# Filler matmuls on the tensor engine ahead of early-phase stages (query, turn_x, scores, turn_e, turn_r), counted by a table

A Trainium2 kernel in raw Bass, reviewed for correctness before it was run.

## The reference

~~~python
import numpy as np
import jax
import jax.numpy as jnp
def _softmax(x, axis=-1):
    return jax.nn.softmax(x, axis=axis)
def _gelu(x):
    return jax.nn.gelu(x, approximate=True)
def _silu(x):
    return jax.nn.silu(x)
def _sigmoid(x):
    return jax.nn.sigmoid(x)
def _layernorm(x, axis=-1, eps=1e-05):
    m = jnp.mean(x, axis=axis, keepdims=True)
    v = jnp.var(x, axis=axis, keepdims=True)
    return (x - m) / jnp.sqrt(v + eps)
def _scatter_add(tgt, idx, src, axis=0):
    return tgt.at[idx].add(src)
def _segment_sum(src, seg, n):
    return jax.ops.segment_sum(src, seg, n)
kernel_name = 'mk_xattn_ffn_d2_seqx_r8_17aa67'
def setup_inputs(seed: int=0):
    np.random.seed(seed)
    _w = jnp.asarray
    def _rec_inputs():
        import jax
        import jax.numpy as jnp
        _rk = jax.random.key(seed)
        x = -0.0002928 + 1 * jax.random.normal(jax.random.fold_in(_rk, 1), (128, 64, 128), jnp.float32)
        _lenS = 64 - jax.random.randint(jax.random.fold_in(_rk, 7), (128,), 0, max(1, 64 // 4) + 1, jnp.int32)
        _lenS2 = 64 - jax.random.randint(jax.random.fold_in(_rk, 8), (128,), 0, max(1, 64 // 4) + 1, jnp.int32)
        _ctx_1024P = jax.random.normal(jax.random.fold_in(_rk, 11), (128, 16, 128), jnp.float32)
        _ctx_1024c = jax.random.dirichlet(jax.random.fold_in(_rk, 511), 0.3 * jnp.ones((16,), jnp.float32), (128, 64))
        _ctx_1024t = jnp.einsum('bsk,bkd->bsd', _ctx_1024c, _ctx_1024P)
        _ctx_1024t = _ctx_1024t * jax.lax.rsqrt(jnp.mean(jnp.square(_ctx_1024t)) + 1e-12) * 0.953939
        ctx_1024 = -1.39393e-06 + 0.999914 * (_ctx_1024t + 0.3 * jax.random.normal(jax.random.fold_in(_rk, 611), (128, 64, 128), jnp.float32))
        return (x, ctx_1024)
    x, ctx_1024 = _rec_inputs()
    def _L0_xattn_setup():
        import jax, jax.numpy as jnp
        import numpy as np
        H = 16
        key = jax.random.key(seed)
        ks = jax.random.split(key, 11)
        B, S, D = (2, 256, 128)
        sc = 0.02
        return {'q_in': jax.random.normal(ks[0], (B, S, D), jnp.float32), 'k_in': jax.random.normal(ks[1], (B, S, D), jnp.float32), 'v_in': jax.random.normal(ks[2], (B, S, D), jnp.float32), 'Wq': jax.random.normal(ks[3], (D, D), jnp.float32) * sc, 'bq': jax.random.normal(ks[4], (D,), jnp.float32) * sc, 'Wk': jax.random.normal(ks[5], (D, D), jnp.float32) * sc, 'bk': jax.random.normal(ks[6], (D,), jnp.float32) * sc, 'Wv': jax.random.normal(ks[7], (D, D), jnp.float32) * sc, 'bv': jax.random.normal(ks[8], (D,), jnp.float32) * sc, 'Wo': jax.random.normal(ks[9], (D, D), jnp.float32) * sc, 'bo': jax.random.normal(ks[10], (D,), jnp.float32) * sc}
    _L0_xattn_all = _L0_xattn_setup()
    _L0_xattn_in = {k: v for k, v in _L0_xattn_all.items() if k in ('Wq', 'bq', 'Wk', 'bk', 'Wv', 'bv', 'Wo', 'bo')}
    del _L0_xattn_all
    def _L0_ffn_setup():
        import jax, jax.numpy as jnp
        import numpy as np
        D_MODEL = 128
        N_EXPERTS = 8
        TOP_K = 2
        key = jax.random.key(seed)
        ks = jax.random.split(key, 8)
        d, e = (D_MODEL, N_EXPERTS)
        s = 1.0 / np.sqrt(d)
        return {'x': jax.random.normal(ks[0], (4, 256, d), dtype=jnp.float32), 'W_gate': jax.random.uniform(ks[1], (d, e), jnp.float32, -s, s), 'b_gate': jax.random.uniform(ks[2], (e,), jnp.float32, -s, s), 'W1': jax.random.uniform(ks[3], (e, d, d), jnp.float32, -s, s), 'b1': jax.random.uniform(ks[4], (e, d), jnp.float32, -s, s), 'W2': jax.random.uniform(ks[5], (e, d, d), jnp.float32, -s, s), 'b2': jax.random.uniform(ks[6], (e, d), jnp.float32, -s, s)}
    _L0_ffn_all = _L0_ffn_setup()
    _L0_ffn_in = {k: v for k, v in _L0_ffn_all.items() if k in ('W_gate', 'b_gate', 'W1', 'b1', 'W2', 'b2')}
    del _L0_ffn_all
    def _L1_xattn_setup():
        import jax, jax.numpy as jnp
        import numpy as np
        D_MODEL = 128
        NUM_HEADS = 16
        HEAD_DIM = D_MODEL // NUM_HEADS
        B, S = (2, 256)
        def _xavier(key, shape, fan_in, fan_out):
            a = jnp.sqrt(6.0 / (fan_in + fan_out)).astype(jnp.float32)
            return jax.random.uniform(key, shape, jnp.float32, -a, a)
        key = jax.random.key(seed)
        ks = jax.random.split(key, 7)
        Q = jax.random.normal(ks[0], (B, S, D_MODEL), jnp.float32)
        K = jax.random.normal(ks[1], (B, S, D_MODEL), jnp.float32)
        V = jax.random.normal(ks[2], (B, S, D_MODEL), jnp.float32)
        Wq = _xavier(ks[3], (NUM_HEADS, D_MODEL, HEAD_DIM), D_MODEL, HEAD_DIM)
        Wk = _xavier(ks[4], (NUM_HEADS, D_MODEL, HEAD_DIM), D_MODEL, HEAD_DIM)
        Wv = _xavier(ks[5], (NUM_HEADS, D_MODEL, HEAD_DIM), D_MODEL, HEAD_DIM)
        Wd = _xavier(ks[6], (D_MODEL, D_MODEL), D_MODEL, D_MODEL)
        return {'Q': Q, 'K': K, 'V': V, 'Wq': Wq, 'Wk': Wk, 'Wv': Wv, 'Wd': Wd}
    _L1_xattn_all = _L1_xattn_setup()
    _L1_xattn_in = {k: v for k, v in _L1_xattn_all.items() if k in ('Wq', 'Wk', 'Wv', 'Wd')}
    del _L1_xattn_all
    def _L1_ffn_setup():
        import jax, jax.numpy as jnp
        import numpy as np
        from jax import lax
        T, B, I, M, O = (32, 64, 128, 128, 128)
        def _xavier(key, shape):
            fan_out, fan_in = shape
            limit = float(np.sqrt(6.0 / (fan_in + fan_out)))
            return jax.random.uniform(key, shape, jnp.float32, -limit, limit)
        key = jax.random.key(seed)
        ks = jax.random.split(key, 9)
        x = jax.random.normal(ks[0], (T, B, I), jnp.float32)
        return {'x': x, 'wf': _xavier(ks[1], (M, I)), 'uf': _xavier(ks[2], (M, M)), 'bf': jnp.zeros((M,), jnp.float32), 'wi': _xavier(ks[3], (M, I)), 'ui': _xavier(ks[4], (M, M)), 'bi': jnp.zeros((M,), jnp.float32), 'wc': _xavier(ks[5], (M, I)), 'uc': _xavier(ks[6], (M, M)), 'bc': jnp.zeros((M,), jnp.float32), 'wo': _xavier(ks[7], (O, I)), 'uo': _xavier(ks[8], (O, M)), 'bo': jnp.zeros((O,), jnp.float32), 'in_c': jnp.zeros((M,), jnp.float32)}
    _L1_ffn_all = _L1_ffn_setup()
    _L1_ffn_in = {k: v for k, v in _L1_ffn_all.items() if k in ('wf', 'uf', 'bf', 'wi', 'ui', 'bi', 'wc', 'uc', 'bc', 'wo', 'uo', 'bo', 'in_c')}
    del _L1_ffn_all
    return {'x': x, 'ctx_1024': ctx_1024, 'L0_xattn_Wq': _L0_xattn_in['Wq'], 'L0_xattn_bq': _L0_xattn_in['bq'], 'L0_xattn_Wk': _L0_xattn_in['Wk'], 'L0_xattn_bk': _L0_xattn_in['bk'], 'L0_xattn_Wv': _L0_xattn_in['Wv'], 'L0_xattn_bv': _L0_xattn_in['bv'], 'L0_xattn_Wo': _L0_xattn_in['Wo'], 'L0_xattn_bo': _L0_xattn_in['bo'], 'L0_ffn_W_gate': _L0_ffn_in['W_gate'], 'L0_ffn_b_gate': _L0_ffn_in['b_gate'], 'L0_ffn_W1': _L0_ffn_in['W1'], 'L0_ffn_b1': _L0_ffn_in['b1'], 'L0_ffn_W2': _L0_ffn_in['W2'], 'L0_ffn_b2': _L0_ffn_in['b2'], 'L1_xattn_Wq': _L1_xattn_in['Wq'], 'L1_xattn_Wk': _L1_xattn_in['Wk'], 'L1_xattn_Wv': _L1_xattn_in['Wv'], 'L1_xattn_Wd': _L1_xattn_in['Wd'], 'L1_ffn_wf': _L1_ffn_in['wf'], 'L1_ffn_uf': _L1_ffn_in['uf'], 'L1_ffn_bf': _L1_ffn_in['bf'], 'L1_ffn_wi': _L1_ffn_in['wi'], 'L1_ffn_ui': _L1_ffn_in['ui'], 'L1_ffn_bi': _L1_ffn_in['bi'], 'L1_ffn_wc': _L1_ffn_in['wc'], 'L1_ffn_uc': _L1_ffn_in['uc'], 'L1_ffn_bc': _L1_ffn_in['bc'], 'L1_ffn_wo': _L1_ffn_in['wo'], 'L1_ffn_uo': _L1_ffn_in['uo'], 'L1_ffn_bo': _L1_ffn_in['bo'], 'L1_ffn_in_c': _L1_ffn_in['in_c']}
def reference(x, ctx_1024, L0_xattn_Wq, L0_xattn_bq, L0_xattn_Wk, L0_xattn_bk, L0_xattn_Wv, L0_xattn_bv, L0_xattn_Wo, L0_xattn_bo, L0_ffn_W_gate, L0_ffn_b_gate, L0_ffn_W1, L0_ffn_b1, L0_ffn_W2, L0_ffn_b2, L1_xattn_Wq, L1_xattn_Wk, L1_xattn_Wv, L1_xattn_Wd, L1_ffn_wf, L1_ffn_uf, L1_ffn_bf, L1_ffn_wi, L1_ffn_ui, L1_ffn_bi, L1_ffn_wc, L1_ffn_uc, L1_ffn_bc, L1_ffn_wo, L1_ffn_uo, L1_ffn_bo, L1_ffn_in_c):
    import jax
    import jax.numpy as jnp
    def _L0_xattn_ref(q_in, k_in, v_in, Wq, bq, Wk, bk, Wv, bv, Wo, bo):
        import jax, jax.numpy as jnp
        import numpy as np
        H = 16
        B, S, D = q_in.shape
        hd = D // H
        q = q_in @ Wq.T + bq
        k = k_in @ Wk.T + bk
        v = v_in @ Wv.T + bv
        q = q.reshape(B, S, H, hd).transpose(0, 2, 1, 3)
        k = k.reshape(B, S, H, hd).transpose(0, 2, 1, 3)
        v = v.reshape(B, S, H, hd).transpose(0, 2, 1, 3)
        scores = jnp.einsum('bhqd,bhkd->bhqk', q, k) / jnp.sqrt(jnp.float32(hd))
        probs = jax.nn.softmax(scores, axis=-1)
        attn = jnp.einsum('bhqk,bhkd->bhqd', probs, v)
        concat = attn.transpose(0, 2, 1, 3).reshape(B, S, D)
        return concat @ Wo.T + bo
    def _L0_ffn_ref(x, W_gate, b_gate, W1, b1, W2, b2):
        import jax, jax.numpy as jnp
        import numpy as np
        D_MODEL = 128
        N_EXPERTS = 8
        TOP_K = 2
        B, T, d = x.shape
        xf = x.reshape(-1, d)
        scores = xf @ W_gate + b_gate
        topk_val, topk_idx = jax.lax.top_k(scores, TOP_K)
        onehot = jax.nn.one_hot(topk_idx, N_EXPERTS, dtype=xf.dtype)
        w = jnp.einsum('nk,nke->ne', topk_val, onehot)
        h = jax.nn.relu(jnp.einsum('nd,edh->neh', xf, W1) + b1)
        y = jnp.einsum('neh,ehd->ned', h, W2) + b2
        out = jnp.einsum('ned,ne->nd', y, w)
        return out.reshape(B, T, d)
    def _L1_xattn_ref(Q, K, V, Wq, Wk, Wv, Wd):
        import jax, jax.numpy as jnp
        import numpy as np
        D_MODEL = 128
        NUM_HEADS = 16
        HEAD_DIM = D_MODEL // NUM_HEADS
        B, S = (2, 256)
        def _xavier(key, shape, fan_in, fan_out):
            a = jnp.sqrt(6.0 / (fan_in + fan_out)).astype(jnp.float32)
            return jax.random.uniform(key, shape, jnp.float32, -a, a)
        q = jnp.einsum('bsd,hdk->bhsk', Q, Wq)
        k = jnp.einsum('btd,hdk->bhtk', K, Wk)
        v = jnp.einsum('btd,hdk->bhtk', V, Wv)
        scale = 1.0 / jnp.sqrt(jnp.asarray(HEAD_DIM, q.dtype))
        scores = jnp.einsum('bhsk,bhtk->bhst', q, k) * scale
        attn = jax.nn.softmax(scores, axis=-1)
        ctx = jnp.einsum('bhst,bhtk->bhsk', attn, v)
        concat = jnp.transpose(ctx, (0, 2, 1, 3)).reshape(ctx.shape[0], ctx.shape[2], -1)
        out = jnp.einsum('bsd,ed->bse', concat, Wd)
        return out
    def _L1_ffn_ref(x, wf, uf, bf, wi, ui, bi, wc, uc, bc, wo, uo, bo, in_c):
        import jax, jax.numpy as jnp
        import numpy as np
        from jax import lax
        T, B, I, M, O = (32, 64, 128, 128, 128)
        def _xavier(key, shape):
            fan_out, fan_in = shape
            limit = float(np.sqrt(6.0 / (fan_in + fan_out)))
            return jax.random.uniform(key, shape, jnp.float32, -limit, limit)
        batch = x.shape[1]
        c0 = jnp.broadcast_to(in_c, (batch, in_c.shape[0]))
        def step(c, xt):
            ft = jax.nn.sigmoid(xt @ wf.T + c @ uf.T + bf)
            it = jax.nn.sigmoid(xt @ wi.T + c @ ui.T + bi)
            gt = jnp.tanh(xt @ wc.T + c @ uc.T + bc)
            c = ft * c + it * gt
            return (c, None)
        c_final, _ = lax.scan(step, c0, x)
        h = jnp.tanh(jnp.einsum('tbi,oi->tbo', x, wo) + c_final @ uo.T + bo)
        return h
    x = x + _L0_xattn_ref(_layernorm(x, axis=-1), ctx_1024, ctx_1024, L0_xattn_Wq, L0_xattn_bq, L0_xattn_Wk, L0_xattn_bk, L0_xattn_Wv, L0_xattn_bv, L0_xattn_Wo, L0_xattn_bo)
    x = x + _L0_ffn_ref(_layernorm(x, axis=-1), L0_ffn_W_gate, L0_ffn_b_gate, L0_ffn_W1, L0_ffn_b1, L0_ffn_W2, L0_ffn_b2)
    x = x + _L1_xattn_ref(_layernorm(x, axis=-1), ctx_1024, ctx_1024, L1_xattn_Wq, L1_xattn_Wk, L1_xattn_Wv, L1_xattn_Wd)
    x = x + _L1_ffn_ref(_layernorm(x, axis=-1), L1_ffn_wf, L1_ffn_uf, L1_ffn_bf, L1_ffn_wi, L1_ffn_ui, L1_ffn_bi, L1_ffn_wc, L1_ffn_uc, L1_ffn_bc, L1_ffn_wo, L1_ffn_uo, L1_ffn_bo, L1_ffn_in_c)
    return x
_drawn_inputs = setup_inputs
def setup_inputs(seed=0):
    import zlib
    import numpy as np
    out = dict(_drawn_inputs(seed))
    spreads = {'L1_ffn_bf': (0.0, 0.8),
     'L1_ffn_bi': (0.0, 0.8),
     'L1_ffn_bc': (0.0, 0.1),
     'L1_ffn_bo': (0.0, 0.1),
     'L1_ffn_in_c': (0.0, 0.8)}
    factors = {'L0_xattn_Wq': 8.0,
     'L0_xattn_bq': 25.209,
     'L0_xattn_Wk': 8.0,
     'L0_xattn_bk': 64.0,
     'L0_xattn_bv': 4.286}
    for name, (base, spread) in spreads.items():
        noise = np.random.default_rng([zlib.crc32(name.encode()), seed]).standard_normal(out[name].shape)
        drawn = base * np.exp(spread * noise) if base else spread * noise
        out[name] = jnp.asarray(drawn.astype(out[name].dtype))
    for name, factor in factors.items():
        out[name] = (out[name] * factor).astype(out[name].dtype)
    return out
~~~

## The kernel before

This version passed the check below.

Parts that the change does not touch are left out, as marked.

~~~python
from contextlib import ExitStack
import numpy as np
import concourse.bass as bass
from concourse import mybir
P = 128
NT = 64
H = 16
E = 8
EPS = 1e-5
SCALE = 1.0 / float(np.sqrt(8.0))
F32 = mybir.dt.float32
BF16 = mybir.dt.bfloat16
U32 = mybir.dt.uint32
ALU = mybir.AluOpType
ACT = mybir.ActivationFunctionType
AX = mybir.AxisListType
LOADS = [1, 1, 2, 4, 8, 8, 8, 8, 8, 8, 8]
RING = 16
PIECES = 72
TAIL = [("dve", 0, 2), ("pe", 36, 4), ("pool", 2, 4), ("pe", 40, 4), ("pool", 6, 4), ("pe", 44, 4), ("dve", 30, 2),
        ("pool", 10, 4), ("pe", 48, 4), ("pool", 14, 4), ("dve", 32, 2), ("pe", 52, 4), ("pool", 18, 4),
        ("pe", 56, 4), ("pool", 22, 4), ("pe", 60, 4), ("pool", 26, 4), ("dve", 34, 2)]
SIDE = [k for k, part in enumerate(TAIL) if part[0] != "pe"]
MINE = [k for k, part in enumerate(TAIL) if part[0] == "pe"]
NW, EARLY = 9, 5
WARM = 4
WK, WK1, WV, WV1 = range(4)
WF, WI, UC, UO, UF, UI, WC, WX = range(8)
BQ, BK, B1, BF, BI, BC, CI = 0, 1, 2, 10, 11, 12, 13
WIDTHS = [512, 161, 656, 1024, 1024, 256, 1152]
L1, L2, L3 = 5, 8, 13
LAG = {"sA": 2, "pv": 5, "yb": 3, "y0": 3, "e3": 4, "wx0": 10, "turnx": 1, "e1": 4, "p": 5, "e0": 4, "wx1": 4,
       "y1": 3, "e2": 4, "gate": 1, "q": 2, "rt": 4, "turnw": 2, "h0": 2, "sB": 2, "S": 2, "h1": 2, "xin": 1,
       "kv": 1, "re1": 3, "sc": 1, "kvc": 2, "ex0": 3, "gA": 2, "ET3": 4, "xT": 1, "ET1": 4, "wd": 4, "xo1": 4,
       "ET0": 4, "ex1": 3, "ex2": 3, "ET2": 4, "qc": 2, "rT": 4, "weT": 2, "xo0": 10, "gB": 2, "ex3": 3, "re0": 2,
       "st2": 4, "st13": 6, "ag": 1, "uB": 3, "mx1": 3, "mx0": 3, "mx2": 3, "sb1": 3, "gidx": 2, "sb0": 3, "sb2": 3,
       "aT": 5, "c0": 3, "sm": 4, "mx3": 3, "c1": 3, "sb3": 3, "c2": 3, "rc": 4, "c3": 3, "xa": 5, "c4": 3, "uA": 2,
       "c5": 3, "st0": 0, "c6": 3, "gsc": 1, "c7": 3, "c8": 3, "gtop": 1, "gw": 2, "km0": 2, "km1": 2, "wep": 2,
       "hv0": 3, "xb": 3, "vm1": 3, "pw": 0, "hv1": 3}
OFF = (0, L1, L2, L3)
STARTS = (0, 15, 72)
FIRST, LAST = STARTS[0], 80
OUT = NT + 9
SPAN = {"C": (0, NT), "N": (0, NT + L3), "A": (0, NT + L2), "F": (L1, NT), "Z": (L3, NT),
        "W0": (OUT - LAG["wx0"], (NW + 1) // 2), "W1": (OUT - LAG["wx1"], NW // 2)}
USES = [[("pv", "aT", 5, "A", 1, 1), ("y0", "acc", 3, "F", 8, 5), ("e3", "ET3", 4, "A", 1, 1),
         ("q", "qT", 2, "A", 1, 1), ("yb", "acc", 3, "F", 8, 1), ("turnx", "xT", 1, "N", 1, 1),
         ("p", "xa", 5, "A", 1, 1), ("e0", "ET0", 4, "A", 1, 1), ("wx0", "xo0", 10, "W0", 1, 1),
         ("y1", "xm", 3, "F", 1, 1), ("e2", "ET2", 4, "A", 1, 1), ("gate", "sc", 1, "F", 1, 1),
         ("e1", "ET1", 4, "A", 1, 1), ("turnw", "weT", 2, "F", 1, 1), ("rt", "rT", 4, "A", 1, 1),
         ("h0", "hT0", 2, "F", 1, 1), ("wx1", "xo1", 4, "W1", 1, 1), ("S0", "D0", 2, "A", 1, 1),
         ("S1", "D1", 2, "A", 1, 1), ("S2", "D2", 2, "A", 1, 1), ("S3", "D3", 2, "A", 1, 1),
         ("h1", "hT1", 2, "F", 1, 1), ("kv", "kvc", 1, "C", 1, 1)],
        [("pv", "aT", 5, "A", 1, 1), ("yb", "acc", 3, "F", 8, 1), ("y0", "acc", 3, "F", 8, 5),
         ("e3", "ET3", 4, "A", 1, 1), ("wx0", "xo0", 10, "W0", 1, 1), ("turnx", "xT", 1, "N", 1, 1),
         ("e1", "ET1", 4, "A", 1, 1), ("p", "xa", 5, "A", 1, 1), ("e0", "ET0", 4, "A", 1, 1),
         ("wx1", "xo1", 4, "W1", 1, 1), ("y1", "xm", 3, "F", 1, 1), ("e2", "ET2", 4, "A", 1, 1),
         ("gate", "sc", 1, "F", 1, 1), ("q", "qT", 2, "A", 1, 1), ("rt", "rT", 4, "A", 1, 1),
         ("turnw", "weT", 2, "F", 1, 1), ("h0", "hT0", 2, "F", 1, 1), ("S0", "D0", 2, "A", 1, 1),
         ("S1", "D1", 2, "A", 1, 1), ("S2", "D2", 2, "A", 1, 1), ("S3", "D3", 2, "A", 1, 1),
         ("h1", "hT1", 2, "F", 1, 1), ("kv", "kvc", 1, "C", 1, 1)],
        [("turnw", "weT", 2, "F", 1, 1), ("gate", "sc", 1, "F", 1, 1), ("h0", "hT0", 2, "F", 1, 1),
         ("e1", "ET1", 4, "A", 1, 1), ("p", "xa", 5, "A", 1, 1), ("turnx", "xT", 1, "N", 1, 1),
         ("y1", "xm", 3, "F", 1, 1), ("y0", "acc", 3, "F", 8, 5), ("wx1", "xo1", 4, "W1", 1, 1),
         ("e0", "ET0", 4, "A", 1, 1), ("q", "qT", 2, "A", 1, 1), ("kv", "kvc", 1, "C", 1, 1),
         ("e2", "ET2", 4, "A", 1, 1), ("h1", "hT1", 2, "F", 1, 1), ("e3", "ET3", 4, "A", 1, 1),
         ("S0", "D0", 2, "A", 1, 1), ("S1", "D1", 2, "A", 1, 1), ("S2", "D2", 2, "A", 1, 1),
         ("S3", "D3", 2, "A", 1, 1), ("pv", "aT", 5, "A", 1, 1), ("rt", "rT", 4, "A", 1, 1),
         ("wx0", "xo0", 10, "W0", 1, 1), ("yb", "acc", 3, "F", 8, 1)]]
AHEAD = {"y0": (0, 0, -1), "wx0": (-1, -2, 1), "turnx": (0, 0, -1), "e1": (0, 0, -1), "p": (0, 0, -1),
         "e0": (0, 0, -1), "wx1": (0, 1, 0), "y1": (0, 0, 3), "e2": (0, 0, -1), "q": (0, 0, -1), "rt": (0, 0, -1),
         "turnw": (0, 0, 4), "S": (0, 0, -1), "h1": (0, 0, -1), "xin": (0, 0, -1), "sc": (0, 0, -1),
         "ex0": (0, 0, -1), "gA": (-2, 0, 0), "xT": (0, 0, -1), "ET1": (0, 0, -1), "wd": (0, 0, -1),
         "xo1": (2, -1, 0), "ET0": (0, 0, -1), "ex1": (0, 0, -1), "ex2": (0, 0, -1), "ET2": (0, 0, -1),
         "qc": (0, 0, -1), "rT": (0, 0, -1), "weT": (0, 0, -2), "xo0": (-1, -9, 0), "gB": (0, 0, -1),
         "ex3": (0, 0, -1), "st2": (1, 0, 0), "st13": (1, 0, 0), "ag": (1, 0, 0), "gidx": (1, 0, 1),
         "sb0": (0, 0, -1), "sm": (0, 0, -1), "c1": (0, 0, -2), "rc": (0, 0, -1), "c3": (0, 0, -1), "xa": (0, 0, -1),
         "c4": (0, 0, -3), "uA": (-4, 0, 0), "c5": (0, 0, -1), "st0": (0, 0, 1), "c6": (0, 0, 2), "gsc": (0, 0, -1),
         "c7": (0, 0, 3), "c8": (0, 0, -3), "gw": (1, 0, 3), "km0": (1, 0, 1), "km1": (1, 0, 2), "wep": (1, 0, -1),
         "hv0": (0, 0, -1), "vm1": (0, 0, -1), "pw": (0, 0, -1), "hv1": (0, 0, -1)}
def phase(i):
    return max(sum(i >= s for s in STARTS) - 1, 0)
def due(i, name):
    ahead = AHEAD.get(name, (0, 0, 0))
    done = max(r + ahead[phase(r)] for r in range(i - 48, i))
    return range(done + 1, i + ahead[phase(i)] + 1)
def on(t):
    return 0 <= t < NT
def build(nc, x_d, c_d, w_d, out):
    ctx = ExitStack()
    with ctx:
        def sb(name, shape, dt=F32):
            return ctx.enter_context(nc.sbuf_tensor(name, shape, dt))
        sems = {}
        def sig(name):
            if name not in sems:
                sems[name] = ctx.enter_context(nc.semaphore("s_" + name))
            return sems[name]
        x = sb("x", [P, NT, 128])
        cx = sb("cx", [P, NT, 128])
        wgt = [sb(f"w{n}", [P, c]) for n, c in enumerate(WIDTHS)]
        wkv = wgt[0][:, :].rearrange("p (w d) -> p w d", w=4)
        ident = wgt[1][:, 0:128]
        hmask = wgt[1][:, 128:132]
        iota = wgt[1][:, 132:140]
        piece = wgt[1][:, 140:143]
        side = wgt[1][:, 143:145]
        col = wgt[1][:, 145:161]
        wq = wgt[2][:, 0:128]
        wo = wgt[2][:, 128:256]
        bvw = wgt[2][:, 256:384]
        bo0 = wgt[2][:, 384:512]
        wg = wgt[2][:, 512:520]
        bg = wgt[2][:, 520:528]
        w1 = wgt[3][:, :].rearrange("p (e d) -> p e d", e=E)
        w2 = wgt[4][:, :].rearrange("p (e d) -> p e d", e=E)
        b2 = wgt[2][0:PIECES, 528:656]
        wq1 = wgt[5][:, 0:128]
        wd1 = wgt[5][:, 128:256]
        wT = wgt[6][:, 0:1024].rearrange("p (w d) -> p w d", w=8)
        bo1 = wgt[6][:, 1024:1152]
        b2p = sb("b2p", [PIECES, 3, 128], BF16)
        b2s = sb("b2s", [PIECES, 128], BF16)
        identb = sb("identb", [P, 128], BF16)
        xn = sb("xn", [P, 2, 4, 128])
        st = sb("st", [P, 2, 4, 6])
        mv = sb("mv", [P, 2, 4, 2])
        half = sb("half", [P, 4])
        ones = sb("ones", [P, 8])
        nm = sb("nm", [P, 2, 4])
        ve = sb("ve", [P, 2, 4])
        mr = sb("mr", [P, 2, 4])
        rs = sb("rs", [P, 2, 4])
        xT = sb("xT", [P, 2, 3, 128])
        qT = sb("qT", [P, 2, 2, 128])
        kT = sb("kT", [P, 2, 128])
        kv1 = sb("kv1", [P, RING, 256])
        Km = sb("Km", [P, 2, 2, 4, 128])
        Vb = sb("Vb", [P, 2, 4, 2, 4, 4, 16])
        mx = sb("mx", [P, 2, 4, 8])
        Ex = sb("Ex", [P, 2, 4, 512])
        ET = sb("ET", [P, 2, 4, 2, 2, 128])
        h1 = sb("h1", [P, 2, 8, 32])
        h2 = sb("h2", [P, 2, 4, 8, 16])
        sm = sb("sm", [P, 2, 4, 8])
        ri = sb("ri", [P, 2, 2, 4, 4])
        rd = sb("rd", [P, 2, 2, 128])
        rT = sb("rT", [P, 2, 2, 128])
        aT = sb("aT", [P, 2, 2, 128])
        hT = sb("hT", [P, 2, E, 128])
        sc = sb("sc", [P, 2, 8])
        top = sb("top", [P, 2, 8])
        tix = sb("tix", [P, 2, 8], U32)
        tif = sb("tif", [P, 2, 2])
        wa = sb("wa", [P, 2, 8])
        wb = sb("wb", [P, 2, 8])
        we = sb("we", [P, 2, 8])
        wep = sb("wep", [P, 2, PIECES], BF16)
        wer = sb("wer", [P, 2, 8])
        weT = sb("weT", [PIECES, 2, 128], BF16)
        acc = sb("acc", [P, 2, 128])
        CG = sb("CG", [P, 3, 128])
        ig = sb("ig", [P, 2, 64])
        cU = sb("cU", [P, 128])
        banks = [ctx.enter_context(nc.psum_tensor(f"ps{i}", [P, 512], F32)) for i in range(8)]
        lstm = banks[7]
        TG = lstm[:, 384:512]
        starts = [sum(LOADS[:c]) for c in range(len(LOADS) + 1)]
        chunk = [c for c, n in enumerate(LOADS) for _ in range(n)]
        def tiles_of(flat, lo, n):
            return flat[P * 128 * lo:P * 128 * (lo + n)].rearrange("(p t d) -> p t d", p=P, t=n)
        def load_weights(e, n):
            at = P * sum(WIDTHS[:n])
            e.dma_start(wgt[n][:, :], w_d[at:at + P * WIDTHS[n]].rearrange("(p c) -> p c", p=P)).then_inc(sig(f"in_w{n}"), 16)
        def parts(j):
            k = [n for n in range(4) if on(j - OFF[n])]
            return (k[0], k[-1] + 1) if k else (0, 0)
        def sides(j):
            c = [n for n in range(2) if on(j - (L2, 0)[n])]
            return (c[0], c[-1] + 1) if c else (0, 0)
        bank_at, bank_wait, place, user = {}, {}, 0, [None] * 7
        for i in range(FIRST, LAST):
            for name, reader, lag, chain, step, first in USES[phase(i)]:
                made = 0
                for r in due(i, "S" if name[0] == "S" else name):
                    n = r - lag - SPAN[chain][0]
                    if name == "kv" and n in (-1, 0):
                        n = -1 - n
                    if 0 <= n < SPAN[chain][1]:
                        k = (place + (4 if name[0] == "S" else 1) * made) % 7
                        bank_at[name, n + SPAN[chain][0]], bank_wait[name, n + SPAN[chain][0]] = k, user[k]
                        user[k] = (reader, step * n + first)
                        made += 1
                place += max(made, i >= 0)
        def bank_of(name, j):
            return banks[bank_at[name, j]]
        last = bank_of("turnx", NT + L3 - 1)
        ENDS = [b for b in banks[0:7] if b is not last] + [last, lstm]
        def end_bank(k):
            return ENDS[MINE.index(k) % EARLY] if k in MINE else ENDS[5 + 2 * (SIDE.index(k) % 2)]
        def sync_program(e):
            def load_x(c):
                t0, t1 = starts[c], starts[c + 1]
                e.dma_start(x[:, t0:t1, :], tiles_of(x_d, t0, t1 - t0)).then_inc(sig(f"in_x{c}"), 16)
            def load_c(c):
                t0, t1 = starts[c], starts[c + 1]
                e.dma_start(cx[:, t0:t1, :], tiles_of(c_d, t0, t1 - t0)).then_inc(sig(f"in_c{c}"), 16)
            load_x(0)
            load_c(0)
            for c in (1, 2):
                load_c(c)
                load_x(c)
            load_weights(e, 3)
            load_c(3)
            load_x(3)
            load_weights(e, 4)
            load_weights(e, 5)
            load_c(4)
            load_x(4)
            load_weights(e, 6)
            for c in range(5, len(LOADS)):
                load_c(c)
                load_x(c)
            done = 0
            for k, (_, lo, n) in enumerate(TAIL):
                e.wait_ge(sig("out"), k + 1)
                e.dma_start(tiles_of(out, done, n), x[:, lo:lo + n, :]).then_inc(sig("stored"), 16)
                done += n
            e.wait_ge(sig("stored"), 16 * len(TAIL))
        def tensor_program(e):
            def bank(i, name, done=()):
                j = i - LAG["S" if name[0] == "S" else name]
                if name == "kv":
                    j = max(j, 0)
                if bank_wait[name, j] and bank_wait[name, j][0] not in done:
                    e.wait_ge(sig(bank_wait[name, j][0]), bank_wait[name, j][1])
                return banks[bank_at[name, j]]
            def project_bias():
                e.wait_ge(sig("in_w2"), 16)
                e.matmul(lstm[:, 0:128], bvw, wo, start=True, stop=True).then_inc(sig("bvo"), 1)
            def keys_values(i):
                t = i - LAG["kv"]
                if t == 0 or not -1 <= t < NT:
                    return
                b = bank(i, "kv")
                t = max(t, 0)
                if t == 0:
                    e.wait_ge(sig("in_w0"), 16)
                if t == starts[chunk[t]]:
                    e.wait_ge(sig(f"in_c{chunk[t]}"), 16)
                e.matmul(b[:, 0:128], wkv[:, WK, :], cx[:, t, :], start=True, stop=True)
                e.matmul(b[:, 256:384], wkv[:, WK1, :], cx[:, t, :], start=True, stop=True, skip_group_check=True)
                wv = wkv[:, WV:WV1 + 1, :].rearrange("p l (n two d) -> p two l n d", two=2, d=8)
                for s in range(2):
                    for h in range(2):
                        for u in (0, 32):
                            o = b[64 * h + u:64 * h + u + 32, :].rearrange("p (l c) -> p l c", l=2)
                            m = e.matmul(o[:, :, 128 + 64 * s:192 + 64 * s], cx[:, t, 64 * s + u:64 * s + u + 32],
                                         wv[:, h, :, :, :], start=True, stop=True, skip_group_check=True)
                m.then_inc(sig("kv"), 1)
            def turn_x(i):
                j = i - LAG["turnx"]
                lo, hi = parts(j)
                if lo == hi:
                    return
                b = bank(i, "turnx")
                if j == 0:
                    e.wait_ge(sig("in_w1"), 16)
                e.wait_ge(sig("n"), j + 1)
                for k in range(lo, hi):
                    m = e.transpose(b[:, 128 * k:128 * k + 128], xn[:, j % 2, k, :], ident)
                m.then_inc(sig("turnx"), 1)
            def query(i):
                j = i - LAG["q"]
                lo, hi = sides(j)
                if lo == hi:
                    return
                b = bank(i, "q")
                e.wait_ge(sig("xT"), j + 1)
                if j == 0:
                    e.wait_ge(sig("in_w2"), 16)
                if j == L2:
                    e.wait_ge(sig("in_w5"), 16)
                for c in range(lo, hi):
                    m = e.matmul(b[:, 128 * c:128 * c + 128], wq if c else wq1,
                                 xT[:, j % 2, (2, 0)[c], :], start=True, stop=True, skip_group_check=True)
                m.then_inc(sig("q"), 1)
            def scores(i):
                j = i - LAG["S"]
                lo, hi = sides(j)
                if lo == hi:
                    return
                s = j % 2
                b = [bank(i, f"S{r}") for r in range(4)]
                e.wait_ge(sig("qT"), j + 1)
                if hi == 2:
                    e.wait_ge(sig("K0"), j + 1)
                if lo == 0:
                    e.wait_ge(sig("K1"), j - L2 + 1)
                for c in range(lo, hi):
                    for r in range(4):
                        for n in range(2):
                            m = e.matmul(b[r][64 * n:64 * n + 64, 256 * c:256 * c + 256].rearrange("p (j k) -> p j k", j=4),
                                         qT[32 * r:32 * r + 32, s, c, 64 * n:64 * n + 64],
                                         Km[32 * r:32 * r + 32, s, c, :, 64 * n:64 * n + 64],
                                         start=True, stop=True, skip_group_check=True)
                        if c == hi - 1:
                            m.then_inc(sig(f"S{r}"), 1)
            def turn_e(i, r):
                j = i - LAG[f"e{r}"]
                lo, hi = sides(j)
                if lo == hi:
                    return
                b = bank(i, f"e{r}")
                e.wait_ge(sig(f"E{r}"), j + 1)
                for n in range(2 * lo, 2 * hi):
                    m = e.transpose(b[:, 128 * n:128 * n + 128], Ex[:, j % 2, r, 128 * n:128 * n + 128], ident)
                m.then_inc(sig(f"e{r}"), 1)
            def turn_r(i):
                j = i - LAG["rt"]
                lo, hi = sides(j)
                if lo == hi:
                    return
                b = bank(i, "rt")
                e.wait_ge(sig("rd"), j + 1)
                for c in range(lo, hi):
                    m = e.transpose(b[:, 128 * c:128 * c + 128], rd[:, j % 2, c, :], ident)
                m.then_inc(sig("rt"), 1)
            def values(i):
                j = i - LAG["pv"]
                lo, hi = sides(j)
                if lo == hi:
                    return
                b = bank(i, "pv")
                for r in range(4):
                    e.wait_ge(sig(f"ET{r}"), j + 1)
                if hi == 2:
                    e.wait_ge(sig("kvc"), j + 1)
                if lo == 0:
                    e.wait_ge(sig("V1"), j - L2 + 1)
                for c in range(lo, hi):
                    for n in range(2):
                        for w in range(2):
                            for r in range(4):
                                m = e.matmul(b[32 * r:32 * r + 32, 128 * c + 64 * n:128 * c + 64 * n + 64],
                                             Vb[:, c, j % 4, n, r, 2 * w:2 * w + 2, :].rearrange("p a c -> p (a c)"),
                                             ET[:, j % 2, r, c, w, 64 * n:64 * n + 64],
                                             start=(w == 0), stop=(w == 1), skip_group_check=True)
                m.then_inc(sig("pv"), 1)
            def project(i):
                j = i - LAG["p"]
                lo, hi = sides(j)
                if lo == hi:
                    return
                b = bank(i, "p")
                e.wait_ge(sig("aT"), j + 1)
                for c in range(lo, hi):
                    m = e.matmul(b[:, 128 * c:128 * c + 128], aT[:, j % 2, c, :], (wd1, wo)[c],
                                 start=True, stop=True, skip_group_check=True)
                m.then_inc(sig("p"), 1)
            def gate(i):
                t = i - LAG["gate"] - L1
                if not on(t):
                    return
                b = bank(i, "gate")
                e.wait_ge(sig("xT"), t + L1 + 1)
                e.matmul(b[:, 0:8], xT[:, (t + L1) % 2, 1, :], wg, start=True, stop=True).then_inc(sig("gate"), 1)
            def hidden(i, c):
                t = i - LAG[f"h{c}"] - L1
                if not on(t):
                    return
                b = bank(i, f"h{c}")
                e.wait_ge(sig("xT"), t + L1 + 1)
                if t == 0:
                    e.wait_ge(sig("in_w3"), 16)
                for n in range(4):
                    m = e.matmul(b[:, 128 * n:128 * n + 128], w1[:, 4 * c + n, :], xT[:, (t + L1) % 2, 1, :],
                                 start=True, stop=True, skip_group_check=True)
                m.then_inc(sig(f"h{c}"), 1)
            def turn_w(i):
                t = i - LAG["turnw"] - L1
                if not on(t):
                    return
                b = bank(i, "turnw")
                e.wait_ge(sig("wep"), t + 1)
                e.matmul(b[0:PIECES, 0:128], wep[:, t % 2, :], identb[:, :], start=True, stop=True).then_inc(sig("turnw"), 1)
            def experts(i, c):
                t = i - LAG[f"y{c}"] - L1
                if not on(t):
                    return
                b = bank(i, f"y{c}")
                e.wait_ge(sig(f"hT{c}"), t + 1)
                if t == 0:
                    e.wait_ge(sig("in_w4"), 16)
                for n in range(4):
                    m = e.matmul(b[:, 128 * n:128 * n + 128], hT[:, t % 2, 4 * c + n, :], w2[:, 4 * c + n, :],
                                 start=True, stop=True, skip_group_check=True)
                m.then_inc(sig(f"y{c}"), 1)
            def expert_bias(i):
                t = i - LAG["yb"] - L1
                if not on(t):
                    return
                b = bank(i, "yb")
                e.wait_ge(sig("weT"), t + 1)
                if t == 0:
                    e.wait_ge(sig("b2s"), 8)
                e.matmul(b[:, 0:128], weT[:, t % 2, :], b2s[:, :], start=True, stop=True).then_inc(sig("yb"), 1)
            def out_inputs(i, u):
                g = 2 * (i - OUT) + u
                if not 0 <= g < NW + EARLY:
                    return
                if g >= NW:
                    inputs_share(g - NW)
                    return
                b = bank(i, f"wx{u}")
                e.wait_ge(sig("xT"), 4 * g + 4 + L3)
                for k in range(4):
                    m = e.matmul(b[:, 128 * k:128 * k + 128], cx[:, 4 * g + k, :], wT[:, WX, :], start=True, stop=True,
                                 skip_group_check=True)
                m.then_inc(sig(f"wx{u}"), 1)
            def inputs_share(m):
                lo = TAIL[MINE[m]][1]
                if m == 0:
                    for name, reader, _, chain, step, first in USES[0]:
                        if name != "turnx":
                            e.wait_ge(sig(reader), step * (SPAN[chain][1] - 1) + first)
                if m >= EARLY:
                    e.wait_ge(sig("out"), MINE[m - EARLY] + 1)
                e.wait_ge(sig("xT"), lo + 4 + L3)
                for n in range(4):
                    e.matmul(end_bank(MINE[m])[:, 128 * n:128 * n + 128], cx[:, lo + n, :], wT[:, WX, :], start=(n == 0),
                             stop=False, skip_group_check=True)
            def cell_share(m):
                e.matmul(end_bank(MINE[m])[:, :].rearrange("p (t d) -> p t d", t=4), ident,
                         cU[:, :].unsqueeze(1).to_broadcast([P, 4, 128]), start=False, stop=True,
                         skip_group_check=True).then_inc(sig("pre_pe"), 1)
            def cell_inputs(i):
                t = i - LAG["xin"] - L3
                if not on(t):
                    return
                e.wait_ge(sig("xT"), t + L3 + 1)
                if t == 0:
                    e.wait_ge(sig("wT"), 1)
                else:
                    e.wait_ge(sig("C"), 2 * t + 1)
                for n, w in enumerate((WF, WI, WC)):
                    m = e.matmul(lstm[:, 128 * n:128 * n + 128], wT[:, w, :], cx[:, t, :], start=(n == 0),
                                 stop=False, skip_group_check=True)
                m.then_inc(sig("xin"), 1)
            def step(i, half_step):
                t = i - LAG[("sA", "sB")[half_step]] - L3
                if not on(t):
                    return
                k, o = 2 * t + half_step, 64 * half_step
                e.wait_ge(sig("C"), k + 1)
                for n, w in enumerate((UF, UI, UC)):
                    for g in (0, 32, 64, 96):
                        m = e.matmul(lstm[g:g + 32, 128 * n + o:128 * n + o + 64], wT[:, w, g:g + 32],
                                     CG[:, k % 3, 0:64], start=False, stop=True, skip_group_check=True)
                m.then_inc(sig("z"), 1)
            e.wait_ge(sig("zeros"), 1)
            for n in range(WARM):
                e.matmul(lstm[:, 0:256], acc[:, 0, :], acc[:, :, :], start=True, stop=True)
            for i in range(FIRST, STARTS[1]):
                if i == 2:
                    project_bias()
                for r in due(i, "pv"):
                    values(r)
                for r in due(i, "y0"):
                    experts(r, 0)
                for r in due(i, "e3"):
                    turn_e(r, 3)
                for r in due(i, "q"):
                    query(r)
                for r in due(i, "yb"):
                    expert_bias(r)
                for r in due(i, "turnx"):
                    turn_x(r)
                for r in due(i, "p"):
                    project(r)
                for r in due(i, "e0"):
                    turn_e(r, 0)
                for r in due(i, "wx0"):
                    out_inputs(r, 0)
                for r in due(i, "y1"):
                    experts(r, 1)
                for r in due(i, "e2"):
                    turn_e(r, 2)
                for r in due(i, "gate"):
                    gate(r)
                for r in due(i, "e1"):
                    turn_e(r, 1)
                for r in due(i, "turnw"):
                    turn_w(r)
                for r in due(i, "rt"):
                    turn_r(r)
                for r in due(i, "sA"):
                    step(r, 0)
                for r in due(i, "h0"):
                    hidden(r, 0)
                for r in due(i, "wx1"):
                    out_inputs(r, 1)
                for r in due(i, "S"):
                    scores(r)
                for r in due(i, "h1"):
                    hidden(r, 1)
                for r in due(i, "xin"):
                    cell_inputs(r)
                for r in due(i, "sB"):
                    step(r, 1)
                for r in due(i, "kv"):
                    keys_values(r)
            for i in range(STARTS[1], STARTS[2]):
                for r in due(i, "sA"):
                    step(r, 0)
                for r in due(i, "pv"):
                    values(r)
                for r in due(i, "yb"):
                    expert_bias(r)
# ... lines 520 to 523 left out
                for r in due(i, "wx0"):
                    out_inputs(r, 0)
                for r in due(i, "turnx"):
                    turn_x(r)
                for r in due(i, "e1"):
# ... lines 529 to 535 left out
                for r in due(i, "y1"):
                    experts(r, 1)
                for r in due(i, "e2"):
                    turn_e(r, 2)
                for r in due(i, "gate"):
                    gate(r)
                for r in due(i, "q"):
                    query(r)
                for r in due(i, "rt"):
                    turn_r(r)
                for r in due(i, "turnw"):
# ... lines 547 to 559 left out
            for i in range(STARTS[2], LAST):
# ... lines 561 to 568 left out
                for r in due(i, "p"):
                    project(r)
                for r in due(i, "turnx"):
                    turn_x(r)
                for r in due(i, "y1"):
# ... lines 574 to 582 left out
                for r in due(i, "kv"):
                    keys_values(r)
                for r in due(i, "e2"):
                    turn_e(r, 2)
                for r in due(i, "h1"):
# ... lines 588 to 596 left out
                for r in due(i, "pv"):
                    values(r)
                for r in due(i, "rt"):
                    turn_r(r)
                for r in due(i, "wx0"):
# ... lines 602 to 606 left out
            for n in (5, 6):
                e.matmul(ENDS[n][:, 0:128], ident, bo1, start=True, stop=False, skip_group_check=True)
            e.wait_ge(sig("C"), 2 * NT + 1)
            c_end = CG[:, (2 * NT) % 3, 0:64]
            for n in (5, 6):
                for g in (0, 64):
                    m = e.matmul(ENDS[n][g:g + 64, 0:128], c_end, wT[:, UO, :], start=False, stop=True,
                                 skip_group_check=True)
                m.then_inc(sig("uo"), 1)
            e.wait_ge(sig("cU"), 1)
# ... lines 617 to 620 left out
        def scalar_program(e):
# ... lines 622 to 644 left out
            def turn_x(i):
                j = i - LAG["xT"]
                lo, hi = parts(j)
                if lo == hi:
                    return
                b = bank_of("turnx", j)
                e.wait_ge(sig("turnx"), j + 1)
                if 0 <= j - 2 < NT + L2:
                    e.wait_ge(sig("q"), j - 1)
# ... lines 654 to 664 left out
            def scale(i):
# ... lines 666 to 671 left out
                if j >= 2:
                    e.wait_ge(sig("turnx"), j - 1)
                for k in range(lo, hi):
                    m = e.activation(xn[:, s, k, :], x[:, j - OFF[k], :], ACT.Identity, bias=mr[:, s, k:k + 1],
# ... lines 676 to 712 left out
            def widen(i):
# ... lines 714 to 718 left out
                if j >= 2:
                    e.wait_ge(sig("rt"), j - 1)
                e.activation(rd[:, j % 2, lo:hi, :].rearrange("p c (n d) -> p (c n) d", d=8),
                             ri[:, j % 2, lo:hi, :, :].rearrange("p c r h -> p (c r h)").unsqueeze(2).to_broadcast(
                                 [P, 16 * (hi - lo), 8]), ACT.Copy).then_inc(sig("rd"), 1)
            def turn_r(i):
                j = i - LAG["rT"]
                lo, hi = sides(j)
                if lo == hi:
                    return
                b = bank_of("rt", j)
                e.wait_ge(sig("rt"), j + 1)
                if j >= 2:
                    e.wait_ge(sig("aT"), j - 1)
# ... lines 733 to 766 left out
            def gates(i, half_step):
# ... lines 768 to 772 left out
                e.wait_ge(sig("C"), k + 1)
                e.activation(TG[:, 0:64], lstm[:, o:o + 64], ACT.Tanh, bias=col[:, BF + 4:BF + 5])
                e.activation(TG[:, 64:128], lstm[:, 128 + o:192 + o], ACT.Tanh, bias=col[:, BF + 5:BF + 6])
                e.activation(CG[:, k % 3, 64:128], lstm[:, 256 + o:320 + o], ACT.Tanh,
                             bias=col[:, BC:BC + 1]).then_inc(sig("gates"), 1)
            for n in (0, 1, 2):
# ... lines 779 to 929 left out
        def vector_program(e):
# ... lines 931 to 1110 left out
            for i in range(FIRST, STARTS[1]):
                if i == 3:
                    e.wait_ge(sig("bvo"), 1)
                    e.wait_ge(sig("in_w2"), 16)
                    e.tensor_tensor(bo0, lstm[:, 0:128], bo0, ALU.add).then_inc(sig("bo0"), 1)
                if 1 <= i < 5:
                    bias_pieces(2 * i - 2)
# ... lines 1118 to 1515 left out
def weights(a):
# ... lines 1517 to 1521 left out
    b2[0:PIECES] = np.tile(a["L0_ffn_b2"], (PIECES // E, 1))
# ... lines 1523 to 1546 left out
def kernel(**inputs):
# ... lines 1548 to 1555 left out
    aps = [nc.dram_tensor(name, v.shape, _mybir.dt.from_np(v.dtype), kind="ExternalInput").ap()
           for name, v in arrays.items()]
    out = nc.dram_tensor("out_0_dram", (NT * P * 128,), F32, kind="ExternalOutput").ap()
# ... lines 1559 to 1562 left out
~~~

## The change

During the first few trips of the pipeline the tensor engine waits on other engines between short bursts, so its clock can fall back to the slow state. The change adds a `BUSY` table that names a stage and trip and gives a number of throwaway matmuls. `keep_busy` issues them just before that stage's waits. They multiply two resident weight blocks into an unused column range of the recurrent-cell bank, so no result should change and the later matmuls should run at the fast clock.

~~~diff
--- before.py
+++ after.py
@@ -23,8 +23,10 @@
 SIDE = [k for k, part in enumerate(TAIL) if part[0] != "pe"]
 MINE = [k for k, part in enumerate(TAIL) if part[0] == "pe"]
 NW, EARLY = 9, 5
 WARM = 4
+BUSY = {("q", 0): 4, ("turnx", 1): 4, ("S", 0): 2, ("q", 1): 3, ("S", 1): 2, ("q", 2): 2, ("e2", 0): 4,
+        ("rt", 0): 1, ("S", 2): 1}
 WK, WK1, WV, WV1 = range(4)
 WF, WI, UC, UO, UF, UI, WC, WX = range(8)
 BQ, BK, B1, BF, BI, BC, CI = 0, 1, 2, 10, 11, 12, 13
 WIDTHS = [512, 161, 656, 1024, 1024, 256, 1152]
@@ -234,8 +236,11 @@
                     j = max(j, 0)
                 if bank_wait[name, j] and bank_wait[name, j][0] not in done:
                     e.wait_ge(sig(bank_wait[name, j][0]), bank_wait[name, j][1])
                 return banks[bank_at[name, j]]
+            def keep_busy(name, j):
+                for _ in range(BUSY.get((name, j), 0)):
+                    e.matmul(lstm[:, 128:256], wkv[:, WK, :], wkv[:, WK1, :], start=True, stop=True, skip_group_check=True)
             def project_bias():
                 e.wait_ge(sig("in_w2"), 16)
                 e.matmul(lstm[:, 0:128], bvw, wo, start=True, stop=True).then_inc(sig("bvo"), 1)
             def keys_values(i):
@@ -262,8 +267,9 @@
                 j = i - LAG["turnx"]
                 lo, hi = parts(j)
                 if lo == hi:
                     return
+                keep_busy("turnx", j)
                 b = bank(i, "turnx")
                 if j == 0:
                     e.wait_ge(sig("in_w1"), 16)
                 e.wait_ge(sig("n"), j + 1)
@@ -274,8 +280,9 @@
                 j = i - LAG["q"]
                 lo, hi = sides(j)
                 if lo == hi:
                     return
+                keep_busy("q", j)
                 b = bank(i, "q")
                 e.wait_ge(sig("xT"), j + 1)
                 if j == 0:
                     e.wait_ge(sig("in_w2"), 16)
@@ -289,8 +296,9 @@
                 j = i - LAG["S"]
                 lo, hi = sides(j)
                 if lo == hi:
                     return
+                keep_busy("S", j)
                 s = j % 2
                 b = [bank(i, f"S{r}") for r in range(4)]
                 e.wait_ge(sig("qT"), j + 1)
                 if hi == 2:
@@ -310,8 +318,9 @@
                 j = i - LAG[f"e{r}"]
                 lo, hi = sides(j)
                 if lo == hi:
                     return
+                keep_busy(f"e{r}", j)
                 b = bank(i, f"e{r}")
                 e.wait_ge(sig(f"E{r}"), j + 1)
                 for n in range(2 * lo, 2 * hi):
                     m = e.transpose(b[:, 128 * n:128 * n + 128], Ex[:, j % 2, r, 128 * n:128 * n + 128], ident)
@@ -320,8 +329,9 @@
                 j = i - LAG["rt"]
                 lo, hi = sides(j)
                 if lo == hi:
                     return
+                keep_busy("rt", j)
                 b = bank(i, "rt")
                 e.wait_ge(sig("rd"), j + 1)
                 for c in range(lo, hi):
                     m = e.transpose(b[:, 128 * c:128 * c + 128], rd[:, j % 2, c, :], ident)
~~~

## The check

The check is the build for the chip, then a run in the instruction-level simulator with its race detector on. The run must end, and the outputs must be finite and agree with the reference within bounds. The ways it can end:

A. it passes
B. a data race: two accesses to the same memory (SBUF, PSUM or DRAM) that nothing orders, a PSUM bank conflict among them
C. a semaphore race: a wait that different increments can meet, or an increment or clear that is not ordered with a wait and can change what the wait sees
D. deadlock or hang: instructions wait on each other for ever, whether the build finds the cycle, the simulator stops, or the run times out
E. NaN or inf turns up in an output or on the way
F. wrong values: finite, but they differ from the reference by more than the check allows
G. a read of memory that was never written or still holds another tile's data, or an access out of bounds
H. the build refuses the kernel: no space, an operand or instruction that the hardware rules do not allow, or a check of the builder such as low-precision accumulation
I. the chip stops the program with an error

## The review, before the run

**What is added.** `keep_busy` issues fp32 matmuls into `lstm[:, 128:256]` from `wkv[:, WK, :]` and `wkv[:, WK1, :]`. It has no wait and no increment. The `BUSY` counts sum to 23. With the lags, the trips are:
- i=2: `q` 0 (4), `turnx` 1 (4), `S` 0 (2).
- i=3: `q` 1 (3), `S` 1 (2).
- i=4: `q` 2 (2), `e2` 0 (4), `rt` 0 (1), `S` 2 (1).

**Operands.** `keys_values` at i=0 has t=-1, clamps it to 0 and waits `in_w0` on this same engine. The first filler is at i=2, so `wkv` is loaded. Both operands are [128,128] fp32 and the output is 128 columns inside one bank. No uninitialised read, bad shape or out-of-bounds access.

**Semaphores and deadlock.** Nothing is incremented or awaited. The fillers sit before the existing waits, so every count stays as it was and no cycle can form.

**Values.** `project_bias` writes `lstm[:, 0:128]`, while the fillers write columns 128 to 255. Their `start=True` clears written-bits across the bank but leaves data alone, and the bias product is a complete single-matmul group. The first real use of columns 128 to 255 is `cell_inputs` at i=14, whose first matmul has `start=True`. No value should change.

**Banks 0 to 6.** The rotation in `USES` and `bank_wait` is untouched, and the fillers never write there.

**Bank 7, the least trusted place.** At i=2 the tensor engine runs `project_bias`, which ends in `.then_inc(sig("bvo"), 1)`. The vector program at i=3 waits `bvo` and then runs `e.tensor_tensor(bo0, lstm[:, 0:128], bo0, ALU.add)`, a read of bank 7 on all 128 partitions. It then increments `bo0`.

Before the change, no tensor-engine write to bank 7 came between that read and `cell_inputs`. Now ten fillers follow `project_bias` in the same trip, and more follow at i=3 and i=4. They use different columns but the same bank and the same quadrants. The Trainium skill's PSUM page says that a TensorE write and a VectorE read of one bank and quadrant at the same time collide, disjoint columns included.

**Can anything order the two?** `bvo` orders only the bias matmul before the read, together with the tensor engine's matmuls issued before it, and not the fillers after it.
- For the read to come first, the tensor engine would have to wait, directly or through another engine, on `bo0` or on a vector event from i=3 or later. After `project_bias`, its visible waits up to the `S` 0 fillers are `xT` >= 1, the load `in_w2`, `n` >= 2 and early bank releases. All of these belong to trips 0 to 2.
- For the fillers to come first, the vector engine would need a wait before i=3 on work issued after them. The query evacuation (`qc`, lag 2), if it runs on the vector engine, would cover the four `q` 0 fillers.
- The two `S` 0 fillers precede the score matmuls, whose first consumers (`mx0` and the like) have lag 3 and come after the read. `kv` 1 also follows them, and `kvc` 1 is at i=3. Nothing visible covers these fillers.

**Timing.** If the vector engine is parked on `bvo`, its read starts beside the `q` 0 fillers. If it is held by the query copy, the read lands beside the `turnx` 1 or `S` 0 fillers. Overlap is likely either way.

**How the rest of the kernel treats banks.** `cell_inputs` and `step` wait on `C`, the end of the vector work that reads `TG` in bank 7. The rotating banks are handed over whole. The final `UO` product is built in two separate banks. The fillers are the visible exception to that discipline.

**Remaining doubt.** The detector may compare byte ranges only, in which case columns 0–127 and 128–255 do not meet and the run passes. An omitted vector-side wait could also order part of this.

A 0.33, B 0.60, C 0.01, D 0.01, E 0.01, F 0.02, G 0.01, H 0.005, I 0.005

Forecast: B.

## The result

The version failed with a data race.

~~~text
PsumBankConflict: PSUM bank conflict (core 0): DVE READ(ps7) and the earlier PE WRITE(ps7) both use PSUM bank 7, partitions 0-31, and nothing orders them: the earlier instruction is PE instruction #20 and engine DVE is only synchronized with PE instructions through #16. Two engines may not access one 2048-byte PSUM bank within the same 32-partition quadrant at the same time, reads included and whether or not their bytes overlap (here partitions 0-127 on PE and 0-127 on DVE): the bank is one single-ported RAM per partition and the hardware does not arbitrate. On trn2 the NEFF runs to completion and NRT reports TRAINIUM_NC_ERROR_TYPE_PSUM_COLLISION (NRT_EXEC_COMPLETED_WITH_ERR, code 1004), a colliding read can return corrupted data and a colliding Activation or DVE write is mostly dropped; measured for every pairing of a PE write, an Activation read or write and a DVE read or write in one block, clean across quadrants and across banks. Order the two with a semaphore wait, or put them on different banks. (neuron-cc's scheduler fences such pairs, in a pass concourse does not run; Tile serializes the accesses to each PSUM bank.)
Prior Instruction I-77 :  PE Matmult out=[dt.float32@ps7_set+128:[[512, 128], [1, 128]]] in=[dt.float32@w0_set+128:[[512, 128], [1, 128]], dt.float32@w0_set:[[512, 128], [1, 128]]] start_tensor_calc=True stop_tensor_calc=True tile_size=(128, 128) tile_position=(0, 0) 
Current Instruction I-11936 : DVE TensorTensor wait:S[s_in_w2]>=16 out=[dt.float32@w2_set+384:[[656, 128], [1, 128]]] in=[dt.float32@ps7_set:[[512, 128], [1, 128]], dt.float32@w2_set+384:[[656, 128], [1, 128]]] op=AluOpType.add  update:S[s_bo0]++1
~~~

## The repair

A later version passed the same check. Against the failing version:

~~~diff
--- before.py
+++ after.py
@@ -231,21 +231,21 @@
             e.wait_ge(sig("stored"), 16 * len(TAIL))
         def tensor_program(e):
             def bank(i, name, done=()):
                 j = i - LAG["S" if name[0] == "S" else name]
                 if name == "kv":
                     j = max(j, 0)
                 if bank_wait[name, j] and bank_wait[name, j][0] not in done:
                     e.wait_ge(sig(bank_wait[name, j][0]), bank_wait[name, j][1])
                 return banks[bank_at[name, j]]
-            def keep_busy(name, j):
+            def keep_busy(b, name, j):
                 for _ in range(BUSY.get((name, j), 0)):
-                    e.matmul(lstm[:, 128:256], wkv[:, WK, :], wkv[:, WK1, :], start=True, stop=True, skip_group_check=True)
+                    e.matmul(b[:, 0:128], wkv[:, WK, :], wkv[:, WK1, :], start=True, stop=True, skip_group_check=True)
             def project_bias():
                 e.wait_ge(sig("in_w2"), 16)
                 e.matmul(lstm[:, 0:128], bvw, wo, start=True, stop=True).then_inc(sig("bvo"), 1)
             def keys_values(i):
                 t = i - LAG["kv"]
                 if t == 0 or not -1 <= t < NT:
                     return
                 b = bank(i, "kv")
                 t = max(t, 0)
@@ -262,50 +262,50 @@
                             o = b[64 * h + u:64 * h + u + 32, :].rearrange("p (l c) -> p l c", l=2)
                             m = e.matmul(o[:, :, 128 + 64 * s:192 + 64 * s], cx[:, t, 64 * s + u:64 * s + u + 32],
                                          wv[:, h, :, :, :], start=True, stop=True, skip_group_check=True)
                 m.then_inc(sig("kv"), 1)
             def turn_x(i):
                 j = i - LAG["turnx"]
                 lo, hi = parts(j)
                 if lo == hi:
                     return
-                keep_busy("turnx", j)
                 b = bank(i, "turnx")
+                keep_busy(b, "turnx", j)
                 if j == 0:
                     e.wait_ge(sig("in_w1"), 16)
                 e.wait_ge(sig("n"), j + 1)
                 for k in range(lo, hi):
                     m = e.transpose(b[:, 128 * k:128 * k + 128], xn[:, j % 2, k, :], ident)
                 m.then_inc(sig("turnx"), 1)
             def query(i):
                 j = i - LAG["q"]
                 lo, hi = sides(j)
                 if lo == hi:
                     return
-                keep_busy("q", j)
                 b = bank(i, "q")
+                keep_busy(b, "q", j)
                 e.wait_ge(sig("xT"), j + 1)
                 if j == 0:
                     e.wait_ge(sig("in_w2"), 16)
                 if j == L2:
                     e.wait_ge(sig("in_w5"), 16)
                 for c in range(lo, hi):
                     m = e.matmul(b[:, 128 * c:128 * c + 128], wq if c else wq1,
                                  xT[:, j % 2, (2, 0)[c], :], start=True, stop=True, skip_group_check=True)
                 m.then_inc(sig("q"), 1)
             def scores(i):
                 j = i - LAG["S"]
                 lo, hi = sides(j)
                 if lo == hi:
                     return
-                keep_busy("S", j)
                 s = j % 2
                 b = [bank(i, f"S{r}") for r in range(4)]
+                keep_busy(b[0], "S", j)
                 e.wait_ge(sig("qT"), j + 1)
                 if hi == 2:
                     e.wait_ge(sig("K0"), j + 1)
                 if lo == 0:
                     e.wait_ge(sig("K1"), j - L2 + 1)
                 for c in range(lo, hi):
                     for r in range(4):
                         for n in range(2):
                             m = e.matmul(b[r][64 * n:64 * n + 64, 256 * c:256 * c + 256].rearrange("p (j k) -> p j k", j=4),
@@ -313,31 +313,31 @@
                                          Km[32 * r:32 * r + 32, s, c, :, 64 * n:64 * n + 64],
                                          start=True, stop=True, skip_group_check=True)
                         if c == hi - 1:
                             m.then_inc(sig(f"S{r}"), 1)
             def turn_e(i, r):
                 j = i - LAG[f"e{r}"]
                 lo, hi = sides(j)
                 if lo == hi:
                     return
-                keep_busy(f"e{r}", j)
                 b = bank(i, f"e{r}")
+                keep_busy(b, f"e{r}", j)
                 e.wait_ge(sig(f"E{r}"), j + 1)
                 for n in range(2 * lo, 2 * hi):
                     m = e.transpose(b[:, 128 * n:128 * n + 128], Ex[:, j % 2, r, 128 * n:128 * n + 128], ident)
                 m.then_inc(sig(f"e{r}"), 1)
             def turn_r(i):
                 j = i - LAG["rt"]
                 lo, hi = sides(j)
                 if lo == hi:
                     return
-                keep_busy("rt", j)
                 b = bank(i, "rt")
+                keep_busy(b, "rt", j)
                 e.wait_ge(sig("rd"), j + 1)
                 for c in range(lo, hi):
                     m = e.transpose(b[:, 128 * c:128 * c + 128], rd[:, j % 2, c, :], ident)
                 m.then_inc(sig("rt"), 1)
             def values(i):
                 j = i - LAG["pv"]
                 lo, hi = sides(j)
                 if lo == hi:
                     return
~~~

## Why

**The fault.** `keep_busy` writes `lstm[:, 128:256]`, and `lstm` is `banks[7]`. In the first trips that bank is not free. `project_bias` writes `lstm[:, 0:128]` at i=2 and ends in `.then_inc(sig("bvo"), 1)`. At the top of trip i=3 the vector engine waits for `bvo` and runs `e.tensor_tensor(bo0, lstm[:, 0:128], bo0, ALU.add)`. Writer and reader touch different columns, but both use bank 7 on all 128 partitions.

**Counting to the message.** Count tensor-engine matmuls and transposes from one.
- The warm-up gives 4.
- `keys_values` at i=0 (t=-1, clamped to 0) gives 2 + 8 = 10, so 14 in all.
- At i=1, `turn_x` with j=0 has `parts(0)` = (0, 1) and gives one transpose, #15. `keys_values` has t=0 and returns.
- At i=2, `project_bias` is #16. `query` with j=0 comes next and opens with `BUSY["q", 0]` = 4 fillers, #17 to #20.

The message says that DVE "is only synchronized with PE instructions through #16" and that the earlier instruction is #20. On this count #16 is the bias matmul, which `bvo` covers, and #20 is the fourth `q` 0 filler. The printed operands agree: `ps7_set+128` as output, with `w0_set+128` and `w0_set` as inputs. The current instruction is the add that updates `s_bo0`.

No edge runs in either direction. `keep_busy` precedes `query`'s own waits, so no wait stands between the bias matmul and those four fillers, and the tensor engine is not held until the read is done. The fillers increment nothing, and at the read DVE had waited for nothing past #16.

**The repair.** Two parts of it act together.
- `e.matmul(b[:, 0:128], wkv[:, WK, :], wkv[:, WK1, :], ...)` moves the filler out of bank 7 into the bank the stage is about to use.
- In each stage `keep_busy` now follows `b = bank(i, ...)` (in `scores`, the `bank` calls for `S0` to `S3`). Where the bank has a previous user, that call waits for that user's reader: `e.wait_ge(sig(bank_wait[name, j][0]), bank_wait[name, j][1])`.

The bank's next reader waits for the stage's own semaphore. The stage's last matmul or transpose into that bank raises it, after the fillers in tensor-engine order. The fillers therefore sit inside a handover that already existed.

They also do no harm to data. The stage's own matmuls use `start=True` or are transposes. In `turn_x` with j=1 the transpose overwrites columns 0 to 127. In `query`, `scores`, `turn_e` and `turn_r` for the listed trips only c=1 is active, so the results lie above column 127.

This is a cure and not a silencing: bank 7 no longer has an unordered tensor-engine write near the `bo0` add. The new parameter `b` and the argument `b[0]` in `scores` only carry the bank. The `BUSY` table and the fillers' input operands are unchanged.

**Not settled.** The report names one pair. Whether the other fillers of trips 2 to 4 would also have been reported is not run. Nor does the evidence show why #20 is named and not #17, or whether the fillers keep the clock fast in either version.

## On a chip

Yes, if the two overlap in time: the Trainium skill's page "PSUM — Partial Sum Buffer" reports that a TensorE write and a VectorE read of one bank and quadrant raise `PSUM_COLLISION` (status 1004), disjoint columns included, and that colliding reads mostly return wrong data; the tool message gives the same error and says that a colliding read "can return corrupted data". Here the damaged read would be stored in place into `bo0`. Whether the two really meet on a chip for this kernel is not run.

## The review in hindsight

The review forecast B and was right. The deciding step was "`bvo` orders only the bias matmul before the read", followed by a search for an edge in each direction, with the bank and not the columns as the unit.

One emphasis could have lain elsewhere. The review allowed that the query copy, "if it runs on the vector engine", "would cover the four `q` 0 fillers", and it put most weight on the `S` 0 fillers, though under Timing it also named a read that starts beside the `q` 0 fillers. By the count, the reported instruction is the last of those four `q` 0 fillers, and DVE was synchronised only through the bias matmul. The vector lines that would have settled this are left out, so the condition was fair. The visible code did offer a shorter half of the argument: no wait at all stands between `project_bias` and the `q` 0 fillers.

The 0.33 on a pass rested on the doubt that the detector "may compare byte ranges only" and on a possible omitted vector-side wait. The tool applies the same bank-and-quadrant rule that the review itself had cited.

## What to carry to other kernels

Work whose result is thrown away still occupies a PSUM bank, so give it an owner. Before adding a filler matmul, list every access by another engine to that bank and quadrant, whatever the columns, and find what orders each one against the filler. An increment on an earlier matmul does not cover matmuls issued after it. One place to consider for a filler is a bank that its stage has already acquired, ahead of the matmul that signals the stage's reader. Even there, check that the acquiring wait covers every earlier access by another engine, that the stage overwrites the filler's columns or that nothing reads them, and that the filler's `start=True` does not clear the written-bits of an accumulation group still open in that bank.
